# A change to a kernel

A Trainium2 kernel in raw Bass. Each change is traced through the code before it is run; then its result is given, and at the end why.

## The inputs

The reference program's inputs, by name, type and shape:

~~~text
L0_attn_x: float32 [16, 256, 128]
L0_attn_Wq: float32 [128, 1024]
L0_attn_bq: float32 [1024]
L0_attn_Wk: float32 [128, 1024]
L0_attn_bk: float32 [1024]
L0_attn_Wv: float32 [128, 1024]
L0_attn_bv: float32 [1024]
L0_attn_Wo: float32 [1024, 128]
L0_ffn_router_w: float32 [8, 128]
L0_ffn_router_b: float32 [8]
L0_ffn_gate_w: float32 [8, 512, 128]
L0_ffn_up_w: float32 [8, 512, 128]
L0_ffn_down_w: float32 [8, 128, 512]
L1_attn_w_dk: float32 [128, 128]
L1_attn_b_dk: float32 [128]
L1_attn_w_dv: float32 [128, 128]
L1_attn_b_dv: float32 [128]
L1_attn_w_uk: float32 [128, 128]
L1_attn_b_uk: float32 [128]
L1_attn_w_uv: float32 [128, 128]
L1_attn_b_uv: float32 [128]
L1_attn_w_o: float32 [128, 128]
L1_attn_b_o: float32 [128]
L1_ffn_router_w: float32 [128, 8]
L1_ffn_router_b: float32 [8]
L1_ffn_w1: float32 [8, 128, 256]
L1_ffn_b1: float32 [8, 256]
L1_ffn_w2: float32 [8, 256, 128]
L1_ffn_b2: float32 [8, 128]
L1_ffn_sw1: float32 [2, 128, 256]
L1_ffn_sb1: float32 [2, 256]
L1_ffn_sw2: float32 [2, 256, 128]
L1_ffn_sb2: float32 [2, 128]
~~~

## The kernel

This version passes the check below. Parts that the changes do not touch are left out, as marked.

~~~python
from contextlib import ExitStack
import concourse.bass as bass
from concourse import mybir
F32 = mybir.dt.float32
F32R = mybir.dt.float32r
BF16 = mybir.dt.bfloat16
I32 = mybir.dt.int32
U32 = mybir.dt.uint32
ALU = mybir.AluOpType
ACT = mybir.ActivationFunctionType
AX = mybir.AxisListType
P = 128
B, T = 16, 256
NT = B * T
QB = T // P
GT = 512
NG = NT // GT
GB = GT // P
# ... lines 19 to 22 left out
HP = H0 // 2
E0, F0 = 8, 512
FB0 = F0 // P
W0C = 2 * F0 + FB0 * P
# ... lines 27 to 32 left out
XW = P + 4
NB = 2 * NT // P + E0 - 1
STRIDE = NT + GT
IDLE = E0 * STRIDE
BR = 2 * P
XROWS = IDLE + E0 * BR
YROWS = 2 * NT + 2 * E0 * BR + 1
TAB = NB + 1
NB1 = 2 * NT // BR + E0 - 1
NTL = NT // P
RC = dict(iota=(0, E0), eoff=(8, E0), base=(16, E0), rb0=(24, E0), tri=(32, E0 * E0), thr=(96, NTL), jj=(128, TAB),
          tok=(128 + TAB, NTL), thr1=(128 + TAB + NTL, NT // BR))
RCW = 128 + TAB + NTL + NT // BR
class Counter:
    def __init__(self, eng, sem):
        self.eng, self.sem, self.base, self.per, self.k, self.i = eng, sem, 0, 0, 0, None
    def loop(self, i, per, first=0):
        assert self.i is None
        self.base, self.k, self.i, self.per = self.base + self.k - first * per, 0, i, per
        assert self.base >= 0, self.base
    def end(self, count):
        assert self.k == self.per, (self.k, self.per)
        self.base, self.k, self.i = self.base + self.per * count, 0, None
    def value(self):
        v = self.base + self.k
        return v if self.i is None else self.i * self.per + v
    def done(self, ins):
        self.k += 1
        ins.then_inc(self.sem, 1)
        self.eng.wait_ge(self.sem, self.value())
    def done_apart(self, ins, spare):
        self.done(ins)
        self.eng.memset(spare, 0.0)
# ... lines 66 to 69 left out
class Shared:
    pass
def attention0(nc, ctx, g, d):
    sb = lambda name, shape, dt=F32: ctx.enter_context(nc.sbuf_tensor("a0_" + name, shape, dt))
    g.sems = []
    def sem(name):
        g.sems.append(nc.alloc_semaphore("a0_" + name))
        return g.sems[-1]
# ... lines 78 to 82 left out
    wo = sb("wo", [P, HP, P])
# ... lines 84 to 87 left out
    xin = sb("xin", [P, QB, P])
    xres = sb("xres", [P, QB, P])
# ... lines 90 to 99 left out
    ot = sb("ot", [P, HP, T])
    w32 = ot[:].rearrange("p (a h) t -> p a (h t)", a=2)
    res = sb("res", [P, QB, P])
    stats = sb("stats", [P, QB, 6])
    mv = sb("mv", [P, QB, 2])
    veps = sb("veps", [P, QB])
    rstd = sb("rstd", [P, QB])
    halfs = sb("halfs", [P, QB])
    one = sb("one", [P, 1])
    nrm = sb("nrm", [P, QB, XW])
# ... lines 110 to 122 left out
    before = sb("before", [P, P], F32R)
# ... lines 124 to 126 left out
    QK = g.psum[:, 6, :]
    VO = g.psum[:, 7, :]
    loaded_c, loaded_w, x_in = sem("loaded_c"), sem("loaded_w"), sem("x_in")
    consts, w_split = sem("consts"), sem("w_split")
    xtr_ps, xt_act, xt_done = sem("xtr_ps"), sem("xt_act"), sem("xt_done")
    qk_ps, qk_done, v_ps, v_done = sem("qk_ps"), sem("qk_done"), sem("v_ps"), sem("v_done")
    sc_ps, nmx_done, exp_done, prob_done = sem("sc_ps"), sem("nmx_done"), sem("exp_done"), sem("prob_done")
    pt_ps, pt_done, pv_ps, ot_done = sem("pt_ps"), sem("pt_done"), sem("pv_ps"), sem("ot_done")
    y_ps, res_done, xres_done = sem("y_ps"), sem("res_done"), sem("xres_done")
    var_done, rstd_done, nrm_done = sem("var_done"), sem("rstd_done"), sem("nrm_done")
    ntr_ps, nt_act, nt_done = sem("ntr_ps"), sem("nt_act"), sem("nt_done")
# ... lines 138 to 145 stand in the diff
    CONSTS = 8
    SCATTERS = 2 * QB * 16
    rc = lambda name: g.rc[:, RC[name][0]:sum(RC[name])]
    x_d = d["x"].rearrange("b (q p) f -> b p q f", p=P)
    with nc.Block() as block:
        @block.sync
        def _(sp):
            sp.dma_start(xin[:], x_d[0]).then_inc(x_in, 16)
# ... lines 154 to 156 left out
            sp.dma_start(wo[:], d["wo"].rearrange("(h p) n -> p h n", p=P)).then_inc(loaded_c, 16)
            sp.dma_start(g.rc[:], d["rc"]).then_inc(loaded_c, 16)
            sp.dma_start(rw32[:], d["r0w"]).then_inc(loaded_c, 16)
            sp.dma_start(before32[:], d["before"]).then_inc(loaded_c, 16)
            sp.dma_start(g.xs[IDLE:XROWS].rearrange("(p r) f -> p (r f)", p=P), d["fill_idle"]).then_inc(zeroed, 16)
            def clear(c):
                for e in range(E0):
                    at = c * GT + e * STRIDE
                    rows = g.xs[bass.ds(at, GT)] if not isinstance(c, int) else g.xs[at:at + GT]
                    sp.dma_start(rows.rearrange("(p r) f -> p (r f)", p=P), d["fill"][e]).then_inc(zeroed, 16)
            clear(0)
            def loads(j, last=False):
                sp.wait_ge(zeroed, j * (E0 * 16) + (E0 + 1) * 16)
                clear(j + 1)
                for half in range(2):
                    i = j * 2 + half
# ... lines 173 to 182 stand in the diff
        @block.scalar
        def _(act):
            act.dma_start(g.ident[:], d["ident"]).then_inc(loaded_c, 16)
# ... lines 186 to 189 left out
            def activations():
                nc.scalar.activation(xt[:], QK[:, 0:T], ACT.Copy).then_inc(xt_act, 1)
                nc.scalar.activation(xt_h[:], QK[:, 0:T], ACT.Copy).then_inc(xt_act, 1)
            def exps(slot, h):
                for q in range(QB):
                    at = slice(0, P) if q == 0 else slice(P, SW)
                    last = nc.scalar.activation(prob[:, slot, h, at], S[:, 2 * slot + h, at], ACT.Exp,
                                                bias=nmx[:, slot, q, h:h + 1],
                                                accum_out=lsum[:, slot, h, q:q + 1])
                last.then_inc(exp_done, 1)
            act.wait_ge(xtr_ps, 1)
            activations()
            act.wait_ge(nmx_done, 1)
            exps(0, 0)
            exps(0, 1)
            act.sem_inc(ot_done, 1)
            def routed_columns(n):
                act.wait_ge(ntr_ps, n)
                nc.scalar.activation(xr_h[:], QK[:, 0:T], ACT.Copy).then_inc(nt_act, 1)
# ... lines 209 to 237 stand in the diff
        def _(pool):
            nc.gpsimd.memset(halfs[:], -0.5).then_inc(init, 1)
            nc.gpsimd.memset(one[:], 1.0).then_inc(init, 1)
            nc.gpsimd.memset(nrm[:], 0.0).then_inc(init, 1)
            pool.wait_ge(init, 3)
            pool.sem_inc(stage_free, 2)
            pool.sem_inc(kept, 1)
            pool.wait_ge(loaded_c, CONSTS * 16)
            nc.gpsimd.tensor_copy(g.cum[:, QB * 2, :], rc("base")).then_inc(pool_cum, 1)
            def residual_input(i, first):
                pool.wait_ge(x_in, i * 16 + 16)
                if not first:
                    pool.wait_ge(res_done, i)
                nc.gpsimd.tensor_tensor(xres[:], xin[:], one[:].unsqueeze(2).to_broadcast([P, QB, P]), ALU.mult
                                        ).then_inc(xres_done, 1)
# ... lines 253 to 274 left out
            def running_counts(n):
# ... lines 276 to 279 left out
                pool.wait_ge(oh_done, n)
                for k in range(QB * 2):
                    pool.wait_ge(pool_cum, chain + 1 + k)
                    nc.gpsimd.tensor_tensor(g.cum[:, k + 1, :], g.cum[:, k, :].bitcast(F32), oh[:, k, :].bitcast(F32),
                                            ALU.add).then_inc(pool_cum, 1)
                pool.wait_ge(pool_cum, chain + 1 + QB * 2)
                pool.sem_inc(cum_done, 1)
            def scatter_rows(n, q):
                for k in (2 * q, 2 * q + 1):
                    nc.gpsimd.indirect_dma_start(g.xs, bass.IndirectOffsetOnAxis(ap=idx[:, k:k + 1], axis=0),
                                                 nrm[:, q, :], None).then_inc(scattered, 16)
            def scale(slot, n):
                pool.wait_ge(rl_done, n)
                for q, at in enumerate((slice(0, P), slice(P, SW))):
                    last = nc.gpsimd.tensor_tensor(prob[:, slot, 0, at], prob[:, slot, 0, at],
                                                   rl[:, slot, 0, q:q + 1].to_broadcast(prob[:, slot, 0, at].shape), ALU.mult)
# ... lines 296 to 306 stand in the diff
                        residual_input(i, first)
                    if hp == 2 and not first:
                        keep_rows(i)
                    if hp == 3:
                        weights_high(i, half, j)
                    if hp == 4:
                        weights_low(i, half)
                    if hp == 5 and not first:
                        running_counts(i)
                    if hp == 7 and not first:
                        pool.wait_ge(zeroed, (j + half) * (E0 * 16) + 16)
                        pool.wait_ge(idx_done, i)
                        pool.sem_inc(may_scatter, 1)
                        pool.wait_ge(named, i)
                        pool.sem_inc(may_scatter, 1)
                        scatter_rows(i, 0)
# ... lines 323 to 331 stand in the diff
            running_counts(B)
            pool.wait_ge(zeroed, (B // 2 + 1) * (E0 * 16) + 16)
            pool.wait_ge(idx_done, B)
# ... lines 335 to 339 left out
        def _(dve):
# ... lines 341 to 354 left out
            def evac_qk(hp, n):
                dve.wait_ge(qk_ps, n)
                nc.vector.tensor_scalar(qkt[:, hp % 2, 0, :], QK[:, 0:T], bias[:, 0, hp % HP:hp % HP + 1], SCALE, ALU.add, ALU.mult)
                nc.vector.tensor_scalar(qkt[:, hp % 2, 1, :], QK[:, T:2 * T], bias[:, 1, hp % HP:hp % HP + 1], None, ALU.add
                                        ).then_inc(qk_done, 1)
            def evac_v(hp, n):
                dve.wait_ge(v_ps, n)
                nc.vector.tensor_copy(v[:, hp % 4], VO[:, 0:QB * P].rearrange("p (q n) -> p q n", q=QB)
                                      ).then_inc(v_done, 1)
            def maxima(slot, n):
                dve.wait_ge(sc_ps, n)
                nc.vector.reduce_max(nmx[:, slot, 0, :], S[:, 2 * slot:2 * slot + 2, 0:P], AX.X, negate=True)
                nc.vector.reduce_max(nmx[:, slot, 1, :], S[:, 2 * slot:2 * slot + 2, P:SW], AX.X, negate=True).then_inc(nmx_done, 1)
            def normalise(slot, h, n):
                dve.wait_ge(exp_done, n)
                if h == 0:
                    nc.vector.reciprocal(rl[:, slot, h, :], lsum[:, slot, h, :]).then_inc(rl_done, 1)
                    return
                chain.done(nc.vector.reciprocal(rl[:, slot, h, :], lsum[:, slot, h, :]))
                nc.vector.tensor_scalar(prob[:, slot, h, 0:P], prob[:, slot, h, 0:P], rl[:, slot, h, 0:1], None, ALU.mult)
                nc.vector.tensor_scalar(prob[:, slot, h, P:SW], prob[:, slot, h, P:SW], rl[:, slot, h, 1:2], None,
                                        ALU.mult).then_inc(prob_done, 1)
            def residual(n):
                dve.wait_ge(y_ps, n)
                dve.wait_ge(xres_done, n)
# ... lines 380 to 397 stand in the diff
                dve.wait_ge(nt_act, n)
                nc.vector.tensor_tensor(xr_l[:], QK[:, 0:T], xr_h[:].bitcast(F32), ALU.subtract).then_inc(nt_done, 1)
            def logits(n):
                dve.wait_ge(lg_ps, n)
                chain.done_apart(nc.vector.tensor_tensor(lt[:], QK[:, 0:QB * E0].rearrange("p (q e) -> p q e", q=QB),
                                                         rc("rb0").unsqueeze(1).to_broadcast([P, QB, E0]), ALU.add), g.spare[:])
                dve.sem_inc(lg_done, 1)
# ... lines 405 to 411 left out
            def choices(n):
                nc.vector.tensor_tensor(g.gap[:, bass.ds(n * QB - QB, QB)], top[:, :, 0], top[:, :, 1], ALU.subtract)
                nc.vector.tensor_copy(nrm[:, :, P + 1], topi[:, :, 0])
                chain.done(nc.vector.tensor_copy(topf[:], topi[:, :, 0:2]))
                nc.vector.tensor_tensor(oh[:], rc("iota").unsqueeze(1).to_broadcast([P, QB * 2, E0]),
                                        topf[:].rearrange("p q k -> p (q k)").unsqueeze(2).to_broadcast([P, QB * 2, E0]),
                                        ALU.is_equal).then_inc(oh_done, 1)
            def slots(n):
                dve.wait_ge(rk_done, n)
# ... lines 421 to 426 stand in the diff
            evac_qk(1, 2)
            evac_v(1, 2)
            maxima(0, 1)
            evac_qk(2, 3)
            evac_v(2, 3)
# ... lines 432 to 442 stand in the diff
                        logits(i)
                    if hp == 4 and not first:
# ... lines 445 to 475 stand in the diff
                for q in range(QB):
                    last = nc.tensor.transpose(QK[:, q * P:(q + 1) * P], src[:, q, 0:P], g.ident[:])
                last.then_inc(signal, 1)
            def project_qk(hp):
                hp = hp % HP
# ... lines 481 to 491 left out
            def scores(slot, hp):
                heads = [(S[:, 2 * slot + h, :], qkt[h * DK0:(h + 1) * DK0, hp % 2, 0, :],
                          qkt[h * DK0:(h + 1) * DK0, hp % 2, 1, :]) for h in range(2)]
                for out, q, k in heads:
                    nc.tensor.matmul(out[:, 0:P], q[:, 0:P], k[:, 0:P], start=True, stop=True)
                for out, q, k in heads:
                    nc.tensor.matmul(out[:, P:SW], q[:, P:T], k, start=True, stop=False)
                for out, q, k in heads:
                    last = nc.tensor.matmul(out[:, 2 * P:SW], identb[:], mask[:], start=False, stop=True)
                last.then_inc(sc_ps, 1)
            def output(n, signal):
                pe.wait_ge(ot_done, n)
                for q in range(QB):
                    for hp in range(HP):
                        last = nc.tensor.matmul(QK[:, q * P:(q + 1) * P], ot[:, hp, q * P:(q + 1) * P], wo[:, hp, :],
                                                start=hp == 0, stop=hp == HP - 1)
                last.then_inc(signal, 1)
# ... lines 509 to 513 left out
            def ranks(n):
# ... lines 515 to 518 left out
                nc.tensor.matmul(out, g.ones[:], g.cum[:, 0:QB * 2, :].rearrange("p g e -> p (g e)"), start=False, stop=True
                                 ).then_inc(rank_ps, 1)
            pe.wait_ge(loaded_c, CONSTS * 16)
            pe.wait_ge(x_in, 16)
# ... lines 523 to 528 left out
            for s in range(2):
                pe.wait_ge(qk_done, s + 1)
                pe.wait_ge(v_done, s + 1)
# ... lines 532 to 538 stand in the diff
                    pe.wait_ge(prob_done, s + 1)
                    for h in range(2):
                        for t in range(3):
# ... lines 542 to 549 stand in the diff
                    if hp == 3 and not first:
# ... lines 551 to 562 stand in the diff
                        at = slice(h * DK0, (h + 1) * DK0)
                        nc.tensor.matmul(out[:, 0:T], v[:, hp % 4, 0, at], probt[:, hp % 2, h, 0:T], start=True, stop=False)
                    for h in range(2):
                        out = VO[h * DK0:(h + 1) * DK0, :]
# ... lines 567 to 573 left out
                        pe.wait_ge(nt_done, i)
                    if hp == 3 and not first:
# ... lines 576 to 611 stand in the diff
    act_out, hid = sb("act_out", [P, 2, F]), sb("hid", [P, 2, F])
    hid_h, hid_l = sb("hid_h", [P, 2, F], F32R), sb("hid_l", [P, 2, F], F32R)
    y_low = sb("y_low", [P, P])
# ... lines 615 to 621 stand in the diff
        "ht_ps", "hh_done", "hl_done", "down_ps", "low_done", "y_done"))
    x_in = [sem(f"x_in{k}") for k in range(SLOTS)]
# ... lines 624 to 634 left out
    def after(eng, signal, n):
        if not isinstance(n, int) or n > 0:
            eng.wait_ge(signal, n)
    with nc.Block() as block:
        @block.sync
        def _(sp):
            def load(j, u):
                at = in_at[0:1, bass.ds(j, 1)] if not isinstance(j, int) else in_at[0:1, j:j + 1]
# ... lines 643 to 649 stand in the diff
                for u in range(SLOTS):
                    sp.wait_ge(y_out[u], i * 16)
                    load(i * SLOTS + u, u)
            for j in range(NB // SLOTS * SLOTS, NB):
# ... lines 654 to 656 left out
        def _(pool):
            def scatter(j, u):
                pool.wait_ge(y_done, j + 1)
                pool.sem_inc(may_scatter, 1)
# ... lines 661 to 670 left out
        def _(pe):
# ... lines 672 to 702 left out
            def turn_input(j, u, turn):
                pe.wait_ge(x_in[u], turn)
                after(pe, xl_done, j)
                nc.tensor.transpose(XT[:, 0:P], xrow[:, u, 0:P], g.ident[:]).then_inc(xt_ps, 1)
            def step(j, u, turn, looped):
                if looped or 0 <= j < NB:
                    gate_up(j, u)
                if looped or 0 <= j - 1 < NB:
                    turn_hidden(j - 1, (u - 1) % SLOTS)
                if looped or 0 <= j - 2 < NB:
# ... lines 713 to 720 stand in the diff
                for u in range(SLOTS):
                    step(i * SLOTS + u, u, (i + (u + 2) // SLOTS) * 16 + 16, True)
            for j in range(BLOCKS_LOOPED.stop, NB + 2):
                step(j, j % SLOTS, ((j + 2) // SLOTS + 1) * 16, False)
        @block.scalar
        def _(act):
# ... lines 727 to 734 left out
            def rest(j):
                act.wait_ge(down_ps, j + 1)
                after(act, y_done, j)
                nc.scalar.activation(y_low[:], Y[:, P:2 * P], ACT.Copy).then_inc(low_done, 1)
# ... lines 739 to 742 left out
            def step(j, u, looped):
                if looped or 0 <= j < NB:
                    gate(j, u)
                if looped or 0 <= j - 1 < NB:
                    hidden_high(j - 1, u - 1)
                if looped or 0 <= j - 2 < NB:
                    rest(j - 2)
                if looped or j + 2 < NB:
                    input_high(j + 2, u)
# ... lines 752 to 783 stand in the diff
                after(dve, ht_ps, j - 1)
                nc.vector.tensor_tensor(hid[:, u % 2, :], act_out[:, u % 2, :], U[:, u % 2, :], ALU.mult).then_inc(prod_done, 1)
            def hidden_low(j, u):
                dve.wait_ge(hh_done, j + 1)
                nc.vector.tensor_tensor(hid_l[:, u % 2, :], HT[:, u % 2, :], hid_h[:, u % 2, :].bitcast(F32), ALU.subtract
                                        ).then_inc(hl_done, 1)
            def output(j, u):
                dve.wait_ge(low_done, j + 1)
                nc.vector.tensor_tensor(yrow[:, u, :], Y[:, 0:P], y_low[:], ALU.add).then_inc(y_done, 1)
# ... lines 793 to 799 left out
            def step(j, u, looped):
                if looped or 0 <= j < NB:
                    product(j, u)
                if looped or 0 <= j - 1 < NB:
                    hidden_low(j - 1, u - 1)
                if looped or 0 <= j - 2 < NB:
# ... lines 806 to 812 stand in the diff
    sem = lambda name: ctx.enter_context(nc.semaphore("m1_" + name))
    rc = lambda name: g.rc[:, RC[name][0]:sum(RC[name])]
    XSLOTS, YSLOTS = 6, 4
    N = NB1
    expert, w_at, in_at = g.expert, g.w_at, g.in_at
# ... lines 818 to 822 left out
    G, HT, Y, XT = g.psum[:, 0:2, :], g.psum[:, 2:4, :], g.psum[:, 4:6, 0:BR], g.psum[:, 6:8, 0:BR]
    xt_ps, x_done, gate_ps, act_done, ht_ps, ht_done, down_ps, y_done, dest_done = (sem(n) for n in (
        "xt_ps", "x_done", "gate_ps", "act_done", "ht_ps", "ht_done", "down_ps", "y_done", "dest_done"))
    x_in = [sem(f"x_in{k}") for k in range(XSLOTS)]
# ... lines 827 to 831 left out
    with nc.Block() as block:
# ... lines 833 to 913 left out
        def _(dve):
# ... lines 915 to 918 left out
            def output(j):
                dve.wait_ge(down_ps, j + 1)
                after(dve, y_out[j % YSLOTS], j // YSLOTS * 32)
                nc.vector.tensor_copy(yrow[:, j % YSLOTS].rearrange("p h n -> p (h n)"), Y[:, j % 2, :]).then_inc(y_done, 1)
# ... lines 923 to 935 left out
def attention1(nc, ctx, g, d):
    sb = lambda name, shape, dt=F32: ctx.enter_context(nc.sbuf_tensor("a1_" + name, shape, dt))
    g.sems = []
    def sem(name):
        g.sems.append(nc.alloc_semaphore("a1_" + name))
        return g.sems[-1]
# ... lines 942 to 975 left out
    ot = sb("ot", [P, T])
    rt = sb("rt", [P, T])
    stats, mv = sb("stats", [P, QB, 6]), sb("mv", [P, QB, 2])
    veps, rstd, halfs = sb("veps", [P, QB]), sb("rstd", [P, QB]), sb("halfs", [P, QB])
    one = sb("one", [P, 1])
    nrm = sb("nrm", [P, 2, QB, XW])
# ... lines 982 to 985 left out
    ysum, res = sb("ysum", [P, QB, P]), sb("res", [P, QB, P])
    cstats, cmv = sb("cstats", [P, QB, 6]), sb("cmv", [P, QB, 2])
    cveps, crstd = sb("cveps", [P, QB]), sb("crstd", [P, QB])
    rows = sb("rows", [P, QB, P])
# ... lines 990 to 997 left out
    before32, before = sb("before32", [P, P]), sb("before", [P, P], F32R)
# ... lines 999 to 1009 left out
    TB = NB1 + 1
    count, more = sb("count", [P, E1]), sb("more", [P, E1, NT // BR])
    blocks, below, upto = sb("blocks", [P, E1]), sb("below", [P, E1, E1]), sb("upto", [P, E1])
    skip, start = sb("skip", [P, E1]), sb("start", [P, E1])
    done, at_start = sb("done", [P, TB, E1]), sb("at_start", [P, TB])
    idle, row = sb("idle", [P, TB]), sb("row", [P, TB])
# ... lines 1016 to 1019 left out
    loaded, consts, dve_chain, pool_chain = sem("loaded"), sem("consts"), sem("dve_chain"), sem("pool_chain")
    sel_in, sel_done = sem("sel_in"), sem("sel_done")
    lat_ps, lat_done, k_ps, k_done, v_ps, v_done, turn_ps = (sem(n) for n in (
        "lat_ps", "lat_done", "k_ps", "k_done", "v_ps", "v_done", "turn_ps"))
    xsin_done, ksin_done, xcos_done, kcos_done, q_split, k_split = (sem(n) for n in (
        "xsin_done", "ksin_done", "xcos_done", "kcos_done", "q_split", "k_split"))
    stack_ps, stack_act, stack_dve, s1_ps, mx_done, nmx_done, mt_ps, mt_done = (sem(n) for n in (
        "stack_ps", "stack_act", "stack_dve", "s1_ps", "mx_done", "nmx_done", "mt_ps", "mt_done"))
    st_ps, exp_done, pv_ps, osb_done = (sem(n) for n in ("st_ps", "exp_done", "pv_ps", "osb_done"))
    o_ps, o_done, ot_ps, ot_done, y_ps, rt_done, rows_ps, var_done, rstd_done, nrm_done, ntr_ps, nt_act, nt_done = (
        sem(n) for n in ("o_ps", "o_done", "ot_ps", "ot_done", "y_ps", "rt_done", "rows_ps", "var_done", "rstd_done",
                         "nrm_done", "ntr_ps", "nt_act", "nt_done"))
# ... lines 1032 to 1035 left out
    lg_ps, lg_done, lt_ps, lt_done, oh_done, cum_done, rank_ps, rk_done, idx_done = (sem(n) for n in (
        "lg_ps", "lg_done", "lt_ps", "lt_done", "oh_done", "cum_done", "rank_ps", "rk_done", "idx_done"))
# ... lines 1038 to 1042 left out
    count_ps, table, biases, rows_in, zero_rows = (sem(n) for n in ("count_ps", "table", "biases", "rows_in", "zero_rows"))
# ... lines 1044 to 1047 left out
    rc = lambda name: g.rc[:, RC[name][0]:sum(RC[name])]
# ... lines 1049 to 1143 left out
            def maxima(n):
                pe.wait_ge(nmx_done, n)
                for q in range(QB):
                    last = nc.tensor.transpose(R1[0:2 * H1, q * P:(q + 1) * P], mh[:, q, :].bitcast(F32), g.ident[:])
                last.then_inc(mt_ps, 1)
            def scores(t, p):
                for h in (2 * t, 2 * t + 1):
                    out = ST[:, 2 * (t % 2) + h % 2, :]
                    nc.tensor.matmul(out.rearrange("p (k q) -> p k q", k=QB), pick[:, h:h + 1].to_broadcast([P, P]),
                                     mt[:, p].unsqueeze(1).to_broadcast([P, QB, T]), start=True, stop=False)
                    for k in range(QB):
                        last = nc.tensor.matmul(out[:, k * T:(k + 1) * T], k_stk[:, p, h // HG, k * P:(k + 1) * P], q_stk[:, p, h, :],
                                                start=False, stop=k == QB - 1)
                last.then_inc(st_ps, 1)
# ... lines 1158 to 1456 left out
            def exps(t, n):
                act.wait_ge(st_ps, n * NPR + t + 1)
                k = t // 2
                nc.scalar.activation(prob[:, k % 2, 2 * (t % 2):2 * (t % 2) + 2, :], ST[:, 2 * (t % 2):2 * (t % 2) + 2, :],
                                     ACT.Exp, scale=SCALE).then_inc(exp_done, 1)
# ... lines 1462 to 1730 left out
            def maxima(h, bank, n):
                dve.wait_ge(s1_ps, n * H1 + (h + 1 - H1))
                nc.vector.reduce_max(mx[:, :, h:h + 1], bank.rearrange("p (q k) -> p q k", q=QB), AX.X).then_inc(mx_done, 1)
# ... lines 1734 to 1753 left out
            def variances(n):
                dve.wait_ge(rows_ps, n)
                for q in range(QB):
                    last = nc.vector.bn_stats(stats[:, q, :], MISC[:, q * P:(q + 1) * P])
                chain.done_apart(last, g.spare[:])
                for q in range(QB):
                    last = nc.vector.bn_aggr(mv[:, q, :], stats[:, q:q + 1, :])
                chain.done(last)
                nc.vector.tensor_scalar(veps[:], mv[:, :, 1], EPS, None, ALU.add).then_inc(var_done, 1)
            def normalise(p, n):
                dve.wait_ge(rstd_done, n)
                for q in range(QB):
                    last = nc.vector.tensor_scalar(nrm[:, p, q, 0:P], MISC[:, q * P:(q + 1) * P], mv[:, q, 0:1], rstd[:, q:q + 1],
                                                   ALU.subtract, ALU.mult)
                last.then_inc(nrm_done, 1)
# ... lines 1769 to 1799 left out
                nc.vector.tensor_tensor(oh[:], rc("iota").unsqueeze(1).to_broadcast([P, QB * 2, E1]),
                                        topf[:].rearrange("p q k -> p (q k)").unsqueeze(2).to_broadcast([P, QB * 2, E1]),
                                        ALU.is_equal).then_inc(oh_done, 1)
# ... lines 1803 to 1949 left out
                chain.done(nc.vector.tensor_tensor(count[:], R0[:, 0:E1], rc("eoff"), ALU.subtract))
# ... lines 1951 to 1959 left out
                nc.vector.scalar_tensor_tensor(start[:], skip[:], float(BR), rc("eoff"), ALU.mult, ALU.add)
# ... lines 1961 to 1964 left out
                chain.done(nc.vector.tensor_tensor(done[:], wide(rc("iota")), g.expert[:].unsqueeze(2).to_broadcast([P, TB, E1]),
                                                   ALU.is_equal))
# ... lines 1967 to 2012 left out
def final1(nc, ctx, g, d):
    sb = lambda name, shape, dt=F32: ctx.enter_context(nc.sbuf_tensor("f1_" + name, shape, dt))
    sem = lambda name: ctx.enter_context(nc.semaphore("f1_" + name))
    SLOTS = 4
    th, pr = sb("th", [P, NTL]), sb("pr", [P, 2, NTL])
    yin = sb("yin", [P, SLOTS, GB, 2, P])
    part, res = sb("part", [P, GB, P]), sb("res", [P, 2, GB, P])
    stats, mv = sb("stats", [P, GB, 6]), sb("mv", [P, 2, GB, 2])
    veps, rstd, halfs = sb("veps", [P, GB]), sb("rstd", [P, 2, GB]), sb("halfs", [P, GB])
    shift = sb("shift", [P, 2, GB])
    out = sb("out", [P, 2, GB, P])
    th_done, consts, dve_chain, var_done, rstd_done, res_done, shift_done, out_done = (sem(n) for n in (
# ... lines 2025 to 2027 left out
    with nc.Block() as block:
# ... lines 2029 to 2053 left out
        def _(act):
            nc.scalar.activation(th[:], g.gap[:], ACT.Tanh, scale=0.5).then_inc(th_done, 1)
            for n in range(NG):
# ... lines 2057 to 2059 left out
                for b in range(GB):
                    last = nc.scalar.activation(out[:, n % 2, b, :], res[:, n % 2, b, :], ACT.Identity,
                                                scale=rstd[:, n % 2, b:b + 1], bias=shift[:, n % 2, b:b + 1])
                last.then_inc(out_done, 1)
        @block.vector
        def _(dve):
            chain = Counter(dve, dve_chain)
            def residual(n):
                dve.wait_ge(y_in[n % SLOTS], (n // SLOTS + 1) * 16)
                for b in range(GB):
                    k = n * GB + b
                    last = nc.vector.scalar_tensor_tensor(part[:, b, :], yin[:, n % SLOTS, b, 0, :], pr[:, 0, k:k + 1],
                                                          g.x1[:, k * P:(k + 1) * P], ALU.mult, ALU.add)
                chain.done(last)
                if n >= 2:
                    dve.wait_ge(out_done, n - 1)
                for b in range(GB):
                    k = n * GB + b
                    last = nc.vector.scalar_tensor_tensor(res[:, n % 2, b, :], yin[:, n % SLOTS, b, 1, :], pr[:, 1, k:k + 1],
                                                          part[:, b, :], ALU.mult, ALU.add)
                chain.done(last)
                dve.sem_inc(res_done, 1)
                for b in range(GB):
                    last = nc.vector.bn_stats(stats[:, b, :], res[:, n % 2, b, :])
                chain.done_apart(last, g.spare[:])
                for b in range(GB):
                    last = nc.vector.bn_aggr(mv[:, n % 2, b, :], stats[:, b:b + 1, :])
                chain.done(last)
                if n >= 1:
                    dve.wait_ge(rstd_done, n)
                nc.vector.tensor_scalar(veps[:], mv[:, n % 2, :, 1], EPS, None, ALU.add).then_inc(var_done, 1)
# ... lines 2091 to 2103 left out
def layout(inputs):
# ... lines 2105 to 2117 left out
    idle = np.zeros((E0 * BR, XW), np.float32)
# ... lines 2119 to 2125 left out
    half = DH1 // 2
# ... lines 2127 to 2168 left out
def program(nc, d):
    with ExitStack() as ctx:
        g = Shared()
        keep = lambda name, shape, dt=F32: ctx.enter_context(nc.sbuf_tensor(name, shape, dt))
        g.psum = ctx.enter_context(nc.psum_tensor("psum", [P, 8, 512], F32))
        g.spare = keep("spare", [P, 1])
        g.ident = keep("ident", [P, P])
        g.ones = keep("ones", [P, P], F32R)
        g.rc = keep("rc", [P, RCW])
        g.cum = keep("cum", [P, QB * 2 + 1, E0], F32R)
        g.gap = keep("gap", [P, NTL])
        g.x1 = keep("x1", [P, NT])
        xs = [nc.dram_tensor(f"xs{k}", (XROWS, XW), F32).ap() for k in range(2)]
        yt = [nc.dram_tensor(f"yt{k}", (YROWS, P), F32).ap() for k in range(2)]
# ... lines 2183 to 2188 stand in the diff
            nc.all_engine_barrier()
            with ExitStack() as a:
# ... lines 2191 to 2196 left out
        g.expert, g.w_at, g.in_at = keep("expert", [P, NB1 + 1]), keep("w_at", [P, NB1 + 1], I32), keep("in_at", [P, NB1 + 1], I32)
# ... lines 2198 to 2219 left out
~~~

## The check

Each version is built for the chip and then run in the instruction-level simulator with its race detector on. The run must end, and the outputs must be finite and agree with the reference within bounds. A version can fail by a data race, a semaphore race, a deadlock, NaN or inf, wrong values, a read of memory that it has not written, or a refusal by the build. The simulator fills memory that was never written with NaN and refuses most reads of bytes that still belong to an earlier tile.

## Change 1, to the kernel above

~~~diff
--- before.py
+++ after.py
@@ -138,8 +138,8 @@
     init, dve_chain, pool_chain = sem("init"), sem("dve_chain"), sem("pool_chain")
     stage_in = [sem("stage_in0"), sem("stage_in1")]
     stage_free = sem("stage_free")
-    lg_ps, lg_done, oh_done, cum_done, rank_ps, rk_done, idx_done = (sem(n) for n in (
-        "lg_ps", "lg_done", "oh_done", "cum_done", "rank_ps", "rk_done", "idx_done"))
+    lg_ps, lg_done, oh_done, cum_done, rank_ps, rk_done, idx_done, count_ps = (sem(n) for n in (
+        "lg_ps", "lg_done", "oh_done", "cum_done", "rank_ps", "rk_done", "idx_done", "count_ps"))
     zeroed, scattered, kept, pool_cum = sem("zeroed"), sem("scattered"), sem("kept"), sem("pool_cum")
     may_scatter, named = sem("may_scatter"), sem("named")
     rl_done, scaled = sem("rl_done"), sem("scaled")
@@ -173,10 +173,11 @@
                     sp.wait_ge(stage_free, i + 1)
                     sp.dma_start(stage[:, half, :], d["w0"][:, bass.ds(i * (W0C // 2), W0C // 2)]
                                  ).then_inc(stage_in[half], 16)
+                    if last and half:
+                        continue
                     sp.wait_ge(xres_done, i + 1)
                     sp.wait_ge(xtr_ps, i + 1)
-                    nxt = 0 if last and half else i + 1
-                    sp.dma_start(xin[:], x_d[bass.ds(nxt, 1)].rearrange("a p q f -> p (a q) f")).then_inc(x_in, 16)
+                    sp.dma_start(xin[:], x_d[bass.ds(i + 1, 1)].rearrange("a p q f -> p (a q) f")).then_inc(x_in, 16)
             with sp.Fori(0, B // 2 - 1) as j:
                 loads(j)
             loads(B // 2 - 1, last=True)
@@ -209,29 +210,33 @@
             def routed_ranks(n):
                 act.wait_ge(rank_ps, n)
                 nc.scalar.activation(rk[:], QK[:, 0:QB * 2 * E0].rearrange("p (g e) -> p g e", e=E0), ACT.Copy).then_inc(rk_done, 1)
-            def batch(i, first):
+            def batch(i, first, last=False):
                 for hp in range(HP):
                     s = i * HP + hp
-                    act.wait_ge(nmx_done, s + 2)
-                    exps((hp + 1) % 2, 0)
+                    more = not last or hp + 1 < HP
+                    if more:
+                        act.wait_ge(nmx_done, s + 2)
+                        exps((hp + 1) % 2, 0)
                     act.wait_ge(pt_ps, s + 1)
                     nc.scalar.activation(probt[:, hp % 2], PT[:, :, 0:SW], ACT.Copy).then_inc(pt_done, 1)
                     if hp == 2 and not first:
                         routed_columns(i)
-                    if hp == 5:
+                    if hp == 5 and not last:
                         act.wait_ge(xtr_ps, i + 2)
                         activations()
                     if hp == 6 and not first:
                         routed_ranks(i)
-                    exps((hp + 1) % 2, 1)
+                    if more:
+                        exps((hp + 1) % 2, 1)
                     if hp == 0 and not first:
                         act.wait_ge(y_ps, i)
                     act.wait_ge(pv_ps, s + 1)
                     nc.scalar.activation(ot[:, hp, :], VO[:, 0:T], ACT.Identity,
                                          bias=bias[:, 2, hp:hp + 1]).then_inc(ot_done, 1)
             batch(0, True)
-            with act.Fori(1, B) as i:
+            with act.Fori(1, B - 1) as i:
                 batch(i, False)
+            batch(B - 1, False, True)
             routed_columns(B)
             routed_ranks(B)
         @block.gpsimd
@@ -296,11 +301,13 @@
                 last.then_inc(scaled, 1)
             def batch(j, half):
                 i = j * 2 + half
-                first, second = isinstance(j, int) and half == 0, isinstance(j, int) and half == 1
+                whole = isinstance(j, int)
+                first, second, last = whole and i == 0, whole and i == 1, whole and i == B - 1
                 for hp in range(HP):
                     if hp == 1 and not first:
                         power(i)
-                    scale((hp + 1) % 2, i * HP + hp + 2)
+                    if not last or hp + 1 < HP:
+                        scale((hp + 1) % 2, i * HP + hp + 2)
                     if hp == 0 and not (first or second):
                         scatter_rows(i - 1, 1)
                     if hp == 1:
@@ -323,9 +330,11 @@
             scale(0, 1)
             batch(0, 0)
             batch(0, 1)
-            with pool.Fori(1, B // 2) as j:
+            with pool.Fori(1, B // 2 - 1) as j:
                 batch(j, 0)
                 batch(j, 1)
+            batch(B // 2 - 1, 0)
+            batch(B // 2 - 1, 1)
             scatter_rows(B - 1, 1)
             power(B)
             keep_rows(B)
@@ -380,18 +389,20 @@
                 chain.done(nc.vector.tensor_tensor(res[:], QK[:, 0:QB * P].rearrange("p (q n) -> p q n", q=QB), xres[:],
                                                    ALU.add))
                 dve.sem_inc(res_done, 1)
-                for q in range(QB):
-                    last = nc.vector.bn_stats(stats[:, q, :], res[:, q, :])
+                variances(res)
+            def variances(rows):
+                for q in range(QB):
+                    last = nc.vector.bn_stats(stats[:, q, :], rows[:, q, :])
                 chain.done_apart(last, g.spare[:])
                 for q in range(QB):
                     last = nc.vector.bn_aggr(mv[:, q, :], stats[:, q:q + 1, :])
                 chain.done(last)
                 nc.vector.tensor_scalar(veps[:], mv[:, :, 1], EPS, None, ALU.add).then_inc(var_done, 1)
-            def layernorm(n):
+            def layernorm(n, rows=res):
                 dve.wait_ge(rstd_done, n)
                 dve.wait_ge(kept, n)
                 for q in range(QB):
-                    last = nc.vector.tensor_scalar(nrm[:, q, 0:P], res[:, q, :], mv[:, q, 0:1], rstd[:, q:q + 1],
+                    last = nc.vector.tensor_scalar(nrm[:, q, 0:P], rows[:, q, :], mv[:, q, 0:1], rstd[:, q:q + 1],
                                                    ALU.subtract, ALU.mult)
                 last.then_inc(nrm_done, 1)
             def routed_columns(n):
@@ -421,6 +432,31 @@
                 chain.done(nc.vector.tensor_tensor(ohr[:], oh[:].bitcast(F32), rk[:], ALU.mult))
                 chain.done(nc.vector.reduce_sum(slot[:], ohr[:], AX.X))
                 nc.vector.tensor_copy(idx[:], slot[:]).then_inc(idx_done, 1)
+            def tables():
+                t = g.t0
+                wide = lambda a: a.unsqueeze(1).to_broadcast([P, TAB, E0])
+                dve.wait_ge(count_ps, 1)
+                chain.done(nc.vector.tensor_tensor(t.count[:], VO[:, 0:E0], rc("eoff"), ALU.subtract))
+                chain.done(nc.vector.tensor_tensor(t.more[:], t.count[:].unsqueeze(2).to_broadcast([P, E0, NT // P]),
+                                                   rc("thr").unsqueeze(1).to_broadcast([P, E0, NT // P]), ALU.is_gt))
+                chain.done(nc.vector.reduce_sum(t.blocks[:], t.more[:], AX.X))
+                chain.done(nc.vector.tensor_tensor(t.below[:], t.blocks[:].unsqueeze(1).to_broadcast([P, E0, E0]),
+                                                   rc("tri").rearrange("p (a b) -> p a b", a=E0), ALU.mult))
+                chain.done(nc.vector.reduce_sum(t.upto[:], t.below[:], AX.X))
+                nc.vector.tensor_tensor(t.skip[:], t.blocks[:], t.upto[:], ALU.subtract)
+                chain.done(nc.vector.tensor_tensor(t.done[:], wide(t.upto[:]), rc("jj").unsqueeze(2).to_broadcast([P, TAB, E0]),
+                                                   ALU.is_le))
+                nc.vector.scalar_tensor_tensor(t.start[:], t.skip[:], float(P), rc("eoff"), ALU.mult, ALU.add)
+                chain.done(nc.vector.reduce_sum(t.expert[:], t.done[:], AX.X))
+                nc.vector.tensor_scalar(t.idle[:], t.expert[:], float(E0) - 0.5, float(IDLE - (NB - E0 + 1) * P), ALU.is_gt, ALU.mult)
+                nc.vector.tensor_scalar(t.w_at[:], t.expert[:], float(E0 - 1), float(W0C), ALU.min, ALU.mult)
+                chain.done(nc.vector.tensor_tensor(t.done[:], wide(rc("iota")), t.expert[:].unsqueeze(2).to_broadcast([P, TAB, E0]),
+                                                   ALU.is_equal))
+                chain.done(nc.vector.tensor_tensor(t.done[:], t.done[:], wide(t.start[:]), ALU.mult))
+                chain.done(nc.vector.reduce_sum(t.at_start[:], t.done[:], AX.X))
+                chain.done(nc.vector.scalar_tensor_tensor(t.row[:], rc("jj"), float(P), t.at_start[:], ALU.mult, ALU.add))
+                chain.done(nc.vector.tensor_tensor(t.row[:], t.row[:], t.idle[:], ALU.add))
+                chain.done(nc.vector.tensor_scalar(t.in_at[:], t.row[:], float(XROWS - P), None, ALU.min))
             activations(2)
             evac_qk(0, 1)
             evac_v(0, 1)
@@ -432,11 +468,14 @@
             maxima(1, 2)
             normalise(0, 0, 1)
             normalise(0, 1, 2)
-            def batch(i, first):
+            def batch(i, first, last=False):
                 for hp in range(HP):
                     s = i * HP + hp
-                    normalise((hp + 1) % 2, 0, s * 2 + 3)
-                    maxima(hp % 2, s + 3)
+                    more = not last or hp + 1 < HP
+                    if more:
+                        normalise((hp + 1) % 2, 0, s * 2 + 3)
+                    if not last or hp + 2 < HP:
+                        maxima(hp % 2, s + 3)
                     if hp == 2 and not first:
                         routed_columns(i)
                     if hp == 3 and not first:
@@ -445,31 +484,37 @@
                         top_two()
                     if hp == 5 and not first:
                         choices(i)
-                    if hp == 5:
+                    if hp == 5 and not last:
                         activations(i * 2 + 4)
                     if hp == 7 and not first:
                         slots(i)
-                    normalise((hp + 1) % 2, 1, s * 2 + 4)
+                    if more:
+                        normalise((hp + 1) % 2, 1, s * 2 + 4)
                     if hp == 0 and not first:
                         residual(i)
                     if hp == 1 and not first:
                         layernorm(i)
-                    evac_qk(hp + 3, s + 4)
-                    evac_v(hp + 3, s + 4)
+                    if not last or hp + 3 < HP:
+                        evac_qk(hp + 3, s + 4)
+                        evac_v(hp + 3, s + 4)
             batch(0, True)
             dve.sem_inc(dve_chain, LOOPED)
             chain.k += LOOPED
-            with dve.Fori(1, B) as i:
+            with dve.Fori(1, B - 1) as i:
                 chain.loop(i, LOOPED, 1)
                 batch(i, False)
-            chain.end(B)
-            residual(B)
-            layernorm(B)
+            chain.end(B - 1)
+            batch(B - 1, False, True)
+            sums = QK[:, 0:QB * P].rearrange("p (q n) -> p q n", q=QB)
+            dve.wait_ge(y_ps, B)
+            variances(sums)
+            layernorm(B, sums)
             routed_columns(B)
             logits(B)
             top_two()
             choices(B)
             slots(B)
+            tables()
         @block.tensor
         def _(pe):
             def rows_to_columns(src, signal):
@@ -532,7 +577,13 @@
                 project_qk(s + 1)
                 project_v(s + 1)
                 scores(s, s)
-            def batch(i, first):
+            def output_pairs(first, last):
+                for hp in range(first, last):
+                    for q in range(QB):
+                        end = nc.tensor.matmul(QK[:, q * P:(q + 1) * P], ot[:, hp, q * P:(q + 1) * P], wo[:, hp, :],
+                                               start=False, stop=hp == HP - 1 and q == QB - 1)
+                return end
+            def batch(i, first, last=False):
                 for hp in range(HP):
                     s = i * HP + hp
                     pe.wait_ge(scaled, s + 1)
@@ -542,8 +593,9 @@
                             last = nc.tensor.transpose(PT[:, h, t * P:(t + 1) * P],
                                                        prob[:, hp % 2, h, t * P:(t + 1) * P], g.ident[:])
                     last.then_inc(pt_ps, 1)
-                    pe.wait_ge(qk_done, s + 3)
-                    scores(hp % 2, hp + 2)
+                    if not last or hp + 2 < HP:
+                        pe.wait_ge(qk_done, s + 3)
+                        scores(hp % 2, hp + 2)
                     if hp == 2 and not first:
                         pe.wait_ge(nrm_done, i)
                         rows_to_columns(nrm, ntr_ps)
@@ -551,12 +603,15 @@
                         router(i)
                     if hp == 6 and not first:
                         ranks(i)
-                    if hp == 5:
+                    if hp == 5 and not last:
                         pe.wait_ge(x_in, i * 16 + 32)
                         rows_to_columns(xin, xtr_ps)
                     if hp == 0 and not first:
                         output(i * HP + 1, y_ps)
-                    pe.wait_ge(v_done, s + 3)
+                    if not last or hp + 2 < HP:
+                        pe.wait_ge(v_done, s + 3)
+                    else:
+                        pe.wait_ge(ot_done, s + 1)
                     pe.wait_ge(pt_done, s + 1)
                     for h in range(2):
                         out = VO[h * DK0:(h + 1) * DK0, :]
@@ -576,36 +631,40 @@
                         pe.wait_ge(lg_done, i)
                     if hp == 6 and not first:
                         pe.wait_ge(rk_done, i)
+                    if last and hp == 6:
+                        pe.wait_ge(xres_done, B)
+                        pe.wait_ge(ot_done, s + 1)
+                        nc.tensor.matmul(QK[:, 0:QB * P], g.ident[:], xres[:].rearrange("p q n -> p (q n)"), start=True, stop=False)
+                        output_pairs(0, 6)
+                    if last and hp == 7:
+                        output_pairs(6, 7)
+                    if last and hp + 3 >= HP:
+                        continue
                     if hp == 5:
                         pe.wait_ge(xt_done, i + 2)
                     project_qk(hp + 3)
                     pe.wait_ge(ot_done, s + 2)
                     project_v(hp + 3)
             batch(0, True)
-            with pe.Fori(1, B) as i:
+            with pe.Fori(1, B - 1) as i:
                 batch(i, False)
-            pe.wait_ge(qk_done, B * HP + 3)
-            output(B * HP + 1, y_ps)
+            batch(B - 1, False, True)
+            pe.wait_ge(ot_done, B * HP + 1)
+            output_pairs(HP - 1, HP).then_inc(y_ps, 1)
             pe.wait_ge(nrm_done, B)
             rows_to_columns(nrm, ntr_ps)
             pe.wait_ge(nt_done, B)
             router(B)
             pe.wait_ge(lg_done, B)
             ranks(B)
+            nc.tensor.matmul(VO[:, 0:E0], g.ones[:], g.cum[:, QB * 2, :], start=True, stop=True).then_inc(count_ps, 1)
 def routed0(nc, ctx, g, d):
     sb = lambda name, shape, dt=F32: ctx.enter_context(nc.sbuf_tensor("m0_" + name, shape, dt))
     sem = lambda name: ctx.enter_context(nc.semaphore("m0_" + name))
-    rc = lambda name: g.rc[:, RC[name][0]:sum(RC[name])]
     SLOTS = 8
     F, FB, WC, DN = F0, FB0, W0C, 2 * F0
     BLOCKS_LOOPED = range(SLOTS, NB - 2 - (NB - 2) % SLOTS)
-    count, more = sb("count", [P, E0]), sb("more", [P, E0, NT // P])
-    blocks, below, upto = sb("blocks", [P, E0]), sb("below", [P, E0, E0]), sb("upto", [P, E0])
-    skip, start = sb("skip", [P, E0]), sb("start", [P, E0])
-    done = sb("done", [P, TAB, E0])
-    expert, at_start = sb("expert", [P, TAB]), sb("at_start", [P, TAB])
-    idle, row = sb("idle", [P, TAB]), sb("row", [P, TAB])
-    w_at, in_at = sb("w_at", [P, TAB], I32), sb("in_at", [P, TAB], I32)
+    expert, w_at, in_at = g.t0.expert, g.t0.w_at, g.t0.in_at
     xrow = sb("xrow", [P, SLOTS, XW])
     dest = sb("dest", [P, SLOTS], U32)
     x_h, x_l = sb("x_h", [P, 2, P], F32R), sb("x_l", [P, 2, P], F32R)
@@ -615,7 +674,6 @@
     yrow = sb("yrow", [P, SLOTS, P])
     G, U, HT = g.psum[:, 0:2, 0:F], g.psum[:, 2:4, :], g.psum[:, 4:6, 0:F]
     Y, XT = g.psum[:, 6, :], g.psum[:, 7, :]
-    count_ps, table, dve_chain = sem("count_ps"), sem("table"), sem("dve_chain")
     xt_ps, xh_done, xl_done, gate_ps, up_ps, act_done, prod_done = (sem(n) for n in (
         "xt_ps", "xh_done", "xl_done", "gate_ps", "up_ps", "act_done", "prod_done"))
     ht_ps, hh_done, hl_done, down_ps, low_done, y_done = (sem(n) for n in (
@@ -643,7 +701,6 @@
                 row = nc.values_load(at, engines=(mybir.EngineType.SP,), min_val=0, max_val=XROWS - P,
                                      skip_runtime_bounds_check_because="the table's rows are clamped")
                 sp.dma_start(xrow[:, u, :], g.xs[bass.ds(row, P)]).then_inc(x_in[u], 16)
-            sp.wait_ge(table, 1)
             for j in range(SLOTS):
                 load(j, j)
             with sp.Fori(1, NB // SLOTS) as i:
@@ -713,8 +770,6 @@
                     down(j - 2, (u - 2) % SLOTS)
                 if looped or j + 2 < NB:
                     turn_input(j + 2, (u + 2) % SLOTS, turn)
-            nc.tensor.matmul(Y[:, 0:E0], g.ones[:], g.cum[:, QB * 2, :], start=True, stop=True).then_inc(count_ps, 1)
-            pe.wait_ge(table, 1)
             for j in range(-2, BLOCKS_LOOPED.start):
                 step(j, j % SLOTS, ((j + 2) // SLOTS + 1) * 16, False)
             with pe.Fori(BLOCKS_LOOPED.start // SLOTS, BLOCKS_LOOPED.stop // SLOTS) as i:
@@ -752,32 +807,6 @@
             steps(act, step)
         @block.vector
         def _(dve):
-            chain = Counter(dve, dve_chain)
-            def tables():
-                wide = lambda a: a.unsqueeze(1).to_broadcast([P, TAB, E0])
-                dve.wait_ge(count_ps, 1)
-                chain.done(nc.vector.tensor_tensor(count[:], Y[:, 0:E0], rc("eoff"), ALU.subtract))
-                chain.done(nc.vector.tensor_tensor(more[:], count[:].unsqueeze(2).to_broadcast([P, E0, NT // P]),
-                                                   rc("thr").unsqueeze(1).to_broadcast([P, E0, NT // P]), ALU.is_gt))
-                chain.done(nc.vector.reduce_sum(blocks[:], more[:], AX.X))
-                chain.done(nc.vector.tensor_tensor(below[:], blocks[:].unsqueeze(1).to_broadcast([P, E0, E0]),
-                                                   rc("tri").rearrange("p (a b) -> p a b", a=E0), ALU.mult))
-                chain.done(nc.vector.reduce_sum(upto[:], below[:], AX.X))
-                nc.vector.tensor_tensor(skip[:], blocks[:], upto[:], ALU.subtract)
-                chain.done(nc.vector.tensor_tensor(done[:], wide(upto[:]), rc("jj").unsqueeze(2).to_broadcast([P, TAB, E0]),
-                                                   ALU.is_le))
-                nc.vector.scalar_tensor_tensor(start[:], skip[:], float(P), rc("eoff"), ALU.mult, ALU.add)
-                chain.done(nc.vector.reduce_sum(expert[:], done[:], AX.X))
-                nc.vector.tensor_scalar(idle[:], expert[:], float(E0) - 0.5, float(IDLE - (NB - E0 + 1) * P), ALU.is_gt, ALU.mult)
-                nc.vector.tensor_scalar(w_at[:], expert[:], float(E0 - 1), float(WC), ALU.min, ALU.mult)
-                chain.done(nc.vector.tensor_tensor(done[:], wide(rc("iota")), expert[:].unsqueeze(2).to_broadcast([P, TAB, E0]),
-                                                   ALU.is_equal))
-                chain.done(nc.vector.tensor_tensor(done[:], done[:], wide(start[:]), ALU.mult))
-                chain.done(nc.vector.reduce_sum(at_start[:], done[:], AX.X))
-                chain.done(nc.vector.scalar_tensor_tensor(row[:], rc("jj"), float(P), at_start[:], ALU.mult, ALU.add))
-                chain.done(nc.vector.tensor_tensor(row[:], row[:], idle[:], ALU.add))
-                chain.done(nc.vector.tensor_scalar(in_at[:], row[:], float(XROWS - P), None, ALU.min))
-                dve.sem_inc(table, 1)
             def product(j, u):
                 dve.wait_ge(act_done, j + 1)
                 dve.wait_ge(up_ps, j + 1)
@@ -806,7 +835,6 @@
                     output(j - 2, (u - 2) % SLOTS)
                 if looped or j + 2 < NB:
                     input_low(j + 2, (u + 2) % SLOTS)
-            tables()
             steps(dve, step)
 def routed1(nc, ctx, g, d):
     sb = lambda name, shape, dt=F32: ctx.enter_context(nc.sbuf_tensor("m1_" + name, shape, dt))
@@ -2183,6 +2211,15 @@
         g.xs, g.yt = xs[0], yt[0]
         with ExitStack() as c:
             g.w = c.enter_context(nc.sbuf_tensor("w0", [P, 2, E0 * W0C], F32R))
+            table = lambda name, shape, dt=F32: c.enter_context(nc.sbuf_tensor("t0_" + name, shape, dt))
+            g.t0 = t = Shared()
+            t.count, t.more = table("count", [P, E0]), table("more", [P, E0, NT // P])
+            t.blocks, t.below, t.upto = table("blocks", [P, E0]), table("below", [P, E0, E0]), table("upto", [P, E0])
+            t.skip, t.start = table("skip", [P, E0]), table("start", [P, E0])
+            t.done = table("done", [P, TAB, E0])
+            t.expert, t.at_start = table("expert", [P, TAB]), table("at_start", [P, TAB])
+            t.idle, t.row = table("idle", [P, TAB]), table("row", [P, TAB])
+            t.w_at, t.in_at = table("w_at", [P, TAB], I32), table("in_at", [P, TAB], I32)
             with ExitStack() as a:
                 attention0(nc, a, g, d)
             nc.clear_and_free_semaphores(g.sems)
~~~

### Trace

1. The diff, hunk by hunk.
 - Semaphores: `count_ps` joins attention0's list.
 - sync: the last `xin` reload is dropped; `x_in` is touched.
 - scalar: `batch` gains `last`. It guards `exps` and `activations`, and batch B-1 leaves the loop.
 - gpsimd: `last` is computed in `batch`, one `scale` is guarded, and the last pair of batches leaves the loop.
 - vector: `variances(rows)` is split out, and `layernorm` takes `rows`. `tables()` moves in, reading `VO` (bank 7) and writing `g.t0`. `batch` gains `last`, and the final layernorm reads `QK` (bank 6).
 - tensor: `output_pairs` is new and `batch` gains `last`. It adds an identity matmul of `xres` into `QK`, guards on scores, input transposes and projections, and a count matmul into `VO[:, 0:E0]`.
 - routed0: tables, its count matmul and the `table` waits are removed; names now come from `g.t0`.
 - program: `g.t0` tensors are allocated in context `c`.

2. Input loads. With B = 16, `loads(7, last=True)` has i = 14 and i = 15. At i = 14 it waits `xres_done` 15 and `xtr_ps` 15, then loads `x_d[15]`. At i = 15 it continues after the stage load. Loads of x total 16, so `x_in` ends at 256. `residual_input(15)` waits 15*16+16 = 256, and the intended last transpose, in batch 14, waits 14*16+32 = 256. This closes.

3. Scalar. `exps` assigns its own local `last`, so the parameter of `batch` keeps its value there. At hp = 5, `if hp == 5 and not last` waits `xtr_ps` at i + 2: 2 in batch 0, 9 in batch 7, 16 in batch 14, and nothing in batch 15. The tensor queue must therefore produce one `xtr_ps` before the batches plus one in each of batches 0 to 14. Step 6 tests that.

4. gpsimd. `last = whole and i == B - 1` is False for the looped pairs and True only for `batch(7, 1)`. `scale` has its own local `last`. The final batch skips only hp = 7, whose next pair no longer exists. Closed on the printed lines.

5. vector. `chain.loop(i, LOOPED, 1)` subtracts one period and `chain.end(B - 1)` adds 15 periods after `Fori(1, B - 1)`, which is consistent. `variances` assigns `last` in its own scope, and the vector `batch` rebinds nothing printed. The final `variances(sums)` waits `y_ps` B. The intended count is 15 from `output` in batches 1 to 15 plus one at the end, which is 16. `bn_stats` and `tensor_scalar` each take one tensor from PSUM, which the Trainium skill's PSUM page allows. Closed.

6. tensor, the definition: `def batch(i, first, last=False):`. Inside its hp loop stand the older lines `last = nc.tensor.transpose(PT[:, h, t * P:(t + 1) * P],` and `last.then_inc(pt_ps, 1)`. Directly after them comes the new `if not last or hp + 2 < HP:`. Does `last` still hold False there? These lines sit in the body of `batch`, not in a nested function, so the assignment rebinds the parameter to the transpose's instruction object. An object on which `.then_inc` is called is not False; under ordinary Python truth it counts as true. `output_pairs` uses the separate name `end`, but that does not protect this loop. From hp = 0 of batch 0, every printed test of `last` after the transposes therefore sees a true value, in every batch.

7. Batch 0 on the tensor queue, with HP = 8 (the code uses hp == 7 and treats it as the last pair). For hp = 0 to 4, `hp + 2 < HP` holds, so `scores` and the `v_done` wait are emitted as before. `last and hp + 3 >= HP` is false, so `project_qk(hp + 3)` and `project_v` are emitted too. Behaviour up to there is unchanged.
 At hp = 5, `if hp == 5 and not last:` is false. The `x_in` wait and `rows_to_columns(xin, xtr_ps)` are not emitted. Then `if last and hp + 3 >= HP: continue` has 8 >= 8 and skips the `xt_done` wait and both projections.
 The body traced under `Fori(1, B - 1)` suffers the same omission. Only the prologue's one `xtr_ps` increment is left, as the scalar queue's initial `act.wait_ge(xtr_ps, 1)` expects.

8. Who waits on the missing increment? Scalar batch 0, hp = 5: it runs `exps(0, 0)`, waits `pt_ps` 6, copies `probt` and increments `pt_done`. It then meets `act.wait_ge(xtr_ps, 0 + 2)`. The semaphore holds 1, so it stops before `exps(0, 1)`.
 Vector batch 0, hp = 5: `normalise(0, 0, 13)` can pass on `exp_done`, but `normalise(0, 1, 14)` needs the second `exps`, which is never issued. `prob_done` therefore does not reach 7, whatever `activations(4)` waits on.
 Tensor batch 0: hp = 5 can issue its PV matmuls, because `pt_done` 6 precedes the scalar stop. At hp = 6, s = 6, it can pass `pe.wait_ge(scaled, 7)`, since that depends only on the h = 0 half. It then stops at `pe.wait_ge(prob_done, s + 1)`, which is 7.
 sync, i = 1, also waits `xtr_ps` 2. No later tensor instruction in program order can supply that value: the only printed emission of the input transpose inside a batch is the suppressed one. All the queues stand still.

9. Could another failure come earlier? The rogue identity matmul in batch 0 is traced at hp = 6, behind the blocked `prob_done` wait, and it waits `xres_done` 16 as well, so it does not run. Up to hp = 4 the emitted tensor code matches the old version. At hp = 5 the `v_done` wait is kept, since 7 < 8, so the PV matmuls into `VO` keep their guards. Skipping the projections removes writes and adds none, so no new race is seen ahead of the stop.

10. Remaining places, as intended. The identity matmul with `start=True` clears bank 6's written bits and sets those of columns 0 to 255. The `output_pairs` matmuls with `start=False` then accumulate, as the Trainium skill's PSUM page describes. `ot_done` at s + 1 covers pairs 0 to 5 at hp = 6, and pair 6 at hp = 7. In `scores` too, a stop flag covers only part of a group's columns, so the flag placement is not new.
 The moved tables write `t.expert`, `t.w_at` and `t.in_at` before routed0 uses those same objects. The barrier printed near the end of the phase falls between them, though lines beside it are left out. The count matmul waits on nothing new for `g.cum`; `ranks(B)` just before it reads the same groups, but the wait inside that function is left out.

11. Weighing. The rebound `last` is certain on every schedule and bites in the first batch. The tensor queue never makes the second `xtr_ps` increment, scalar waits for it, vector waits on scalar, and tensor waits on vector. The later questions about `QK` and the tables are not reached. The forecast is a hang.

Verdict before the run: it deadlocks (chance of passing: 3 in 100).

### Result

The version deadlocked.

~~~text
DeadlockException: Deadlock detected!
simulate(): machine quiescent with 52 timeline(s) still parked — deadlock:
  core 0 I-1157: parked on SemWait { wait: SyncWait { sync_type: semaphore, id: 106, ant_name: Some("a0_xt_act"), wait_mode: sem_ge_imm, wait_value: Some(4), wait_reg: None }, receive_overhead_ns: 7 }
  core 0 I-163: parked on SemWait { wait: SyncWait { sync_type: semaphore, id: 122, ant_name: Some("a0_xres_done"), wait_mode: sem_ge_reg, wait_value: None, wait_reg: Some("SP_tmp_154") }, receive_overhead_ns: 0 }
  core 0 I-1913: parked on SemWait { wait: SyncWait { sync_type: semaphore, id: 115, ant_name: Some("a0_prob_done"), wait_mode: sem_ge_imm, wait_value: Some(7), wait_reg: None }, receive_overhead_ns: 29 }
[cut]
~~~

## Trying a fix

Step 6 found it: the tensor `batch` rebinds its flag `last`. The PE's `a0_prob_done` >= 7 is step 8's stop, and `a0_xt_act` >= 4 is the vector queue's `activations(4)`. SP's `a0_xres_done` target is in a register, and the message is cut. The flag needs its own name.

~~~diff
--- before.py
+++ after.py
@@ -584,5 +584,5 @@
                                                start=False, stop=hp == HP - 1 and q == QB - 1)
                 return end
-            def batch(i, first, last=False):
+            def batch(i, first, final=False):
                 for hp in range(HP):
                     s = i * HP + hp
@@ -594,5 +594,5 @@
                                                        prob[:, hp % 2, h, t * P:(t + 1) * P], g.ident[:])
                     last.then_inc(pt_ps, 1)
-                    if not last or hp + 2 < HP:
+                    if not final or hp + 2 < HP:
                         pe.wait_ge(qk_done, s + 3)
                         scores(hp % 2, hp + 2)
@@ -604,10 +604,10 @@
                     if hp == 6 and not first:
                         ranks(i)
-                    if hp == 5 and not last:
+                    if hp == 5 and not final:
                         pe.wait_ge(x_in, i * 16 + 32)
                         rows_to_columns(xin, xtr_ps)
                     if hp == 0 and not first:
                         output(i * HP + 1, y_ps)
-                    if not last or hp + 2 < HP:
+                    if not final or hp + 2 < HP:
                         pe.wait_ge(v_done, s + 3)
                     else:
@@ -632,12 +632,12 @@
                     if hp == 6 and not first:
                         pe.wait_ge(rk_done, i)
-                    if last and hp == 6:
+                    if final and hp == 6:
                         pe.wait_ge(xres_done, B)
                         pe.wait_ge(ot_done, s + 1)
                         nc.tensor.matmul(QK[:, 0:QB * P], g.ident[:], xres[:].rearrange("p q n -> p (q n)"), start=True, stop=False)
                         output_pairs(0, 6)
-                    if last and hp == 7:
+                    if final and hp == 7:
                         output_pairs(6, 7)
-                    if last and hp + 3 >= HP:
+                    if final and hp + 3 >= HP:
                         continue
                     if hp == 5:
~~~

No instruction assignment can now change the flag, including a likely one in the left-out PV lines. Batches 0 to 14 transpose the next input, so `xtr_ps` reaches 16, and only batch 15 skips work. The counts of `ot_done`, `y_ps`, `qk_done` and the chain close on the printed lines. The remaining risk is a fault the hang hid, in the seeded sum in bank 6 or the moved tables; it looks modest. Chance of passing: 87 in 100.

The patched version passed the check.

The patched version passed, which confirms that the rebound flag caused the hang; it was not run on a chip. The patch cures the fault: it restores the dropped transposes, scores and projections with their waits, and gives up nothing of the change. The forecast's "`xtr_ps` reaches 16" counts one increment from the left-out prologue, and its rebinding in the PV lines is a guess, marked as likely. The seven renames were tested only together.

## Why change 1 failed

In Python, an assignment anywhere in a function's own body rebinds a parameter of that name; an instruction object then counts as true. That is Python's scoping rule, seen in the code. Before the change, `def batch(i, first):` had no flag to rebind, and `if hp == 5:` stood unguarded.

The increment is absent from the program, so a chip would hang too. The Trainium skill's hang page lists unsatisfiable semaphore waits as a cause (not run).

The trace in hindsight. Step 6 decided it, by following the rebound name; step 8's scalar, vector and tensor chain fits the message, whose printed part shows the vector and tensor waits but not the scalar one. One statement in step 8 is false: "sync, i = 1, also waits `xtr_ps` 2". `sp.wait_ge(xres_done, i + 1)` stands before that wait, and the message parks sync on `a0_xres_done`, so the `xtr_ps` wait is not reached. Pool likely stops in hp = 6 at `scale`'s `rl_done` 8, before the next `residual_input`, so `xres_done` stays at 1.

Step 8 left open "whatever `activations(4)` waits on"; the message gives `xt_act` 4. Step 7's single prologue `xtr_ps` increment rests on left-out tensor lines and is supported by the result.

Step 10's points about the count matmul and bank 6 were not reached in the failing run; the patched version keeps those matmuls and passes. One clause of step 10 is false: `ranks(B)` does not read "the same groups" as the count matmul, since its printed matmul reads `g.cum[:, 0:QB * 2, :]`, groups 0 to 3, and the count matmul reads group `QB * 2`, which is 4.

To carry over. When a change adds a flag parameter to a function that emits instructions, check whether its body assigns that name, as with `last = ...` in a loop, and follow each later test of the flag for the emission it then drops.
